# A change to a kernel

A Trainium2 kernel in raw Bass. Each change is traced through the code before it is run; then its result is given, and at the end why.

## The kernel

This version passes the check below. Parts that the changes do not touch are left out, as marked.

~~~python
from contextlib import ExitStack
import concourse.bass as bass
from concourse import mybir
F32 = mybir.dt.float32
BF16 = mybir.dt.bfloat16
I32 = mybir.dt.int32
ALU = mybir.AluOpType
ACT = mybir.ActivationFunctionType
AX = mybir.AxisListType
P = 128
D = 128
W = D + 1
EPS = 1e-5
BATCH = 7
SKIP = 1 << 17
DIGIT = 256
QUAD = 4
RING = 4
def graph_kernel(nc, x, src, dst, edge_weight, W_enc, b_enc, Wm1, bm1, Wm2, bm2, Wu, bu, gamma, beta,
                 W_out, b_out, W0, b0, W1, b1, fc0, bf0, fc1, bf1, out):
    N = x.shape[0]
    E = src.shape[0]
    T = -(-E // (P * 2 * BATCH)) * 2 * BATCH
    IT = T // (2 * BATCH)
    FULL = E // T
# ... lines 26 to 32 stand in the diff
    UNITS = -(-N // ROWS)
    LAST = N - ROWS
    assert T < DIGIT and N < DIGIT * DIGIT
    with ExitStack() as ctx:
        def sb(name, shape, dt=F32):
            return ctx.enter_context(nc.sbuf_tensor(name, shape, dt))
        def sem(name):
            return ctx.enter_context(nc.semaphore(name))
        def dram(name, shape):
            return nc.dram_tensor(name, shape, F32, kind="Internal").ap()
        msg_sum = dram("msg_sum", [TR, W])
        hop1 = dram("hop1", [TR, W])
        hop2 = dram("hop2", [TR, W])
# ... lines 46 to 51 left out
        before = sb("before", [P, P])
# ... lines 53 to 62 left out
        eps = sb("eps", [P, 1])
        zeros = sb("zeros", [P, ZROWS * W])
        nat = sb("nat", [P, 12, D])
        wT = sb("wT", [P, 9, D])
        gates = sb("gates", [P, 2, 64])
        cols = sb("cols", [P, 7])
        rows = sb("rows", [P, 7, D])
        bfs = sb("bfs", [P, 2])
# ... lines 71 to 75 left out
        raw = sb("raw", [P, 2, T], I32)
        raw_w = sb("raw_w", [P, T])
        edges = sb("edges", [P, T, 4])
# ... lines 79 to 83 left out
        class EdgeSet:
            def __init__(self, name):
                self.same = sb(f"{name}_same", [P, T])
                self.gat = sb(f"{name}_gat", [P, 2, T], I32)
                self.sca = sb(f"{name}_sca", [P, T], I32)
                self.hk = sb(f"{name}_hk", [P, 2])
                self.eq = sb(f"{name}_eq", [P, 4, P])
                self.widx = sb(f"{name}_widx", [P, 2], I32)
        by_dst_set = EdgeSet("dst")
        by_src_set = EdgeSet("src")
# ... lines 94 to 105 left out
        junk = sb("junk", [P, DIGIT])
# ... lines 107 to 111 left out
        st_gat = sb("st_gat", [P, 2, 2, BATCH], I32)
# ... lines 113 to 120 left out
        xin = sb("xin", [P, RING, QUAD, D])
        hin = sb("hin", [P, RING, QUAD, W])
        rin = sb("rin", [P, RING, QUAD, W])
# ... lines 124 to 139 stand in the diff
        s_load = sem("s_load")
        s_edge = sem("s_edge")
        s_fill = sem("s_fill")
        s_zero = sem("s_zero")
# ... lines 144 to 150 stand in the diff
        s_wm = sem("s_wm")
        s_wme = sem("s_wme")
# ... lines 153 to 155 left out
        def link(dve, ins):
            linked[0] += 1
            ins.then_inc(s_dve, 1)
            dve.wait_ge(s_dve, linked[0])
        s_waited = sem("s_waited")
        def own_wait(eng):
            eng.sem_inc(s_waited, 1)
# ... lines 163 to 165 left out
        class SortPass:
            def __init__(self, name):
                self.hot1 = sem(f"{name}_hot1")
                self.used1 = sem(f"{name}_used1")
                self.total = sem(f"{name}_total")
                self.based = sem(f"{name}_based")
                self.hot2 = sem(f"{name}_hot2")
                self.prefix = sem(f"{name}_prefix")
                self.ranked = sem(f"{name}_ranked")
                self.used2 = sem(f"{name}_used2")
                self.placed = sem(f"{name}_placed")
                self.staged = sem(f"{name}_staged")
                self.sent = [sem(f"{name}_sent{h}") for h in range(2)]
                self.loaded = sem(f"{name}_loaded")
                self.chain = sem(f"{name}_chain")
# ... lines 181 to 191 left out
        def make_hot(dve, target, digit, t):
            for j in range(BATCH):
                ins = dve.tensor_scalar(target[:, j, :], digits_b[:, :], digit[:, bass.ds(t + j, 1)], None,
# ... lines 195 to 235 left out
        def ranks_vector(dve, ph, i, h, first, low):
# ... lines 237 to 249 left out
            if low:
                done = i * 8 + h * 4
# ... lines 252 to 279 left out
        def sort_pool(pool, ph, target):
            pool.wait_ge(ph.placed, 2 * IT)
            def batch(i, h, first):
                t = i * (2 * BATCH) + h * BATCH
                if not first:
                    pool.wait_ge(ph.sent[h], i * (16 * BATCH))
                    own_wait(pool)
                pool.tensor_copy(pos[:, h, :], positions[:, bass.ds(t, BATCH)]).then_inc(ph.staged, 1)
                pool.tensor_copy(load4[:, h, :, :], edges[:, bass.ds(t, BATCH), :]).then_inc(ph.staged, 1)
                pool.wait_ge(ph.staged, i * 4 + 2 * h + 2)
                own_wait(pool)
                for j in range(BATCH):
                    pool.indirect_dma_start(
                        target, bass.IndirectOffsetOnAxis(ap=pos[:, h, j:j + 1], axis=0), load4[:, h, j, :],
                        None, bounds_check=P * T - 1, oob_is_err=False).then_inc(ph.sent[h], 16)
# ... lines 295 to 298 left out
                batch(i, 1, False)
        def sort_load(sp, ph, target):
# ... lines 301 to 314 stand in the diff
            link(dve, dve.tensor_scalar(tmp2[:, :], keyf[:, :], -1.0, head_row[:, 0:1], ALU.mult, ALU.add))
            link(dve, dve.tensor_tensor(tmp1[:, :], tmp1[:, :], tmp2[:, :], ALU.mult))
            link(dve, dve.tensor_tensor(tmp2[:, :], keyf[:, :], tmp1[:, :], ALU.add))
            link(dve, dve.scalar_tensor_tensor(out=tmp2[:, 0:T - 1], in0=es.same[:, 1:T], scalar=float(SKIP),
                                               in1=tmp2[:, 0:T - 1], op0=ALU.mult, op1=ALU.add))
            link(dve, dve.tensor_copy(tmp2[:, T - 1:T], tail_row[:, :]))
            link(dve, dve.tensor_copy(es.sca[:, :], tmp2[:, :]))
            link(dve, dve.tensor_copy(es.hk[:, 0:1], keyf[:, 0:1]))
# ... lines 323 to 351 stand in the diff
                self.sorting = sorting
                name = f"e{turn}"
                self.turn, self.es, self.table, self.gathers, self.layer = turn, es, table, gathers, layer
                self.n = BATCH * len(gathers)
                self.staged = sem(f"{name}_staged")
                self.gat = [sem(f"{name}_gat{h}") for h in range(2)]
                self.used = sem(f"{name}_used")
                if layer is not None:
                    self.turned = sem(f"{name}_turned")
                    self.copied = sem(f"{name}_copied")
                    self.mixed = sem(f"{name}_mixed")
                    self.added = sem(f"{name}_added")
                self.messages = sem(f"{name}_messages")
                self.chain = sem(f"{name}_chain")
                self.summed = sem(f"{name}_summed")
                self.sent = [sem(f"{name}_sent{h}") for h in range(2)]
                self.parts, self.joined, self.joinedc, self.stored = s_parts, s_joined, s_joinedc, s_stored
        def edge_pool(pool, ph):
            es = ph.es
            def gather(i, h, first):
                pool.wait_ge(ph.staged, i * 2 + h + 1)
                if not first:
                    pool.wait_ge(ph.used, i * 2 + h - 1)
                own_wait(pool)
                for g, (tab, row, c) in enumerate(ph.gathers):
                    for j in range(BATCH):
                        pool.indirect_dma_start(
                            got[:, h, g, j, 0:c], None, tab,
                            bass.IndirectOffsetOnAxis(ap=st_gat[:, h, g, j:j + 1], axis=0),
                            bounds_check=N - 1, oob_is_err=False).then_inc(ph.gat[h], 16)
# ... lines 382 to 404 left out
        def edge_tensor(pe, ph):
            es = ph.es
# ... lines 407 to 431 left out
            pe.wait_ge(ph.parts, 16 * (ph.turn + 1))
# ... lines 433 to 436 left out
            last.then_inc(ph.joined, 1)
# ... lines 438 to 440 left out
        def edge_scalar(act, ph):
            def batch(i, h, first):
                if ph.layer is not None:
                    for g in range(2):
# ... lines 445 to 447 left out
                        ins = act.activation(gT[:, g, :, :], turned[g], ACT.Copy).then_inc(ph.copied, 1)
                    act.wait_ge(ph.added, i * 2 + h + 1)
                    if not first:
                        act.wait_ge(ph.summed, i * 2 + h)
                    act.activation(msg[:, :, 0:D], pre[:, :, :], ACT.Relu).then_inc(ph.messages, 1)
                else:
                    act.wait_ge(ph.gat[h], i * (16 * ph.n) + 16 * ph.n)
                    if not first:
                        act.wait_ge(ph.summed, i * 2 + h)
                    for j in range(BATCH):
                        last = act.activation(msg[:, j, :], got[:, h, 0, j, :], ACT.Copy,
                                              scale=wcol[:, bass.ds(i * (2 * BATCH) + h * BATCH + j, 1)])
                    last.then_inc(ph.messages, 1)
            batch(0, 0, True)
            batch(0, 1, False)
# ... lines 463 to 474 stand in the diff
                    dve.wait_ge(ph.mixed, i * 2 + h + 1)
                    if not first:
                        dve.wait_ge(ph.messages, i * 2 + h)
                    dve.tensor_tensor(pre[:, :, :], mixed, ww[:, 7 * ph.layer + 2, :].unsqueeze(1)
                                      .to_broadcast([P, BATCH, D]), ALU.add).then_inc(ph.added, 1)
                dve.wait_ge(ph.messages, i * 2 + h + 1)
                dve.wait_ge(ph.gat[h], i * (16 * ph.n) + 16 * ph.n)
# ... lines 482 to 487 left out
                for j in range(BATCH):
                    last = run[:, 1 - h, BATCH - 1, :] if j == 0 else run[:, h, j - 1, :]
                    ins = dve.scalar_tensor_tensor(out=run[:, h, j, :], in0=last,
                                                   scalar=es.same[:, bass.ds(t + j, 1)], in1=msg[:, j, :],
                                                   op0=ALU.mult, op1=ALU.add)
                    ins.then_inc(ph.chain, 1)
                    dve.wait_ge(ph.chain, i * (2 * BATCH) + h * BATCH + j + 1)
                dve.sem_inc(ph.summed, 1)
                if ph.sorting is not None:
                    ranks_vector(dve, ph.sorting, i, h, i is 0, ph.layer == 0)
            link(dve, dve.memset(run[:, 1, BATCH - 1, :], 0.0))
            if ph.layer is not None:
# ... lines 500 to 507 stand in the diff
                batch(i, 0, False, True)
                batch(i, 1, False, True)
            batch(IT - 1, 0, False, False)
            batch(IT - 1, 1, False, False)
            dve.wait_ge(ph.joined, ph.turn + 1)
            dve.tensor_copy(merged[:, :, :], ps[:, 6, :].rearrange("p (b n) -> p b n", b=2)[:, :, 0:W])\
               .then_inc(ph.joinedc, 1)
        def edge_sync(sp, ph):
# ... lines 516 to 519 left out
            sp.wait_ge(ph.stored, 32 * (ph.turn + 1))
        class Unit:
            def __init__(self, i, c):
                self.round = i + c // RING
                self.slot = c % RING
                self.par = c % 2
                self.u = self.round * RING + self.slot
                self.looped = not isinstance(i, int)
                self.base = LAST if not self.looped and self.u == UNITS - 1 else self.u * ROWS
            def after(self, n):
                return self.looped or self.u >= n
        def in_step(eng, stages):
            depth = max(offset for offset, _ in stages)
            first = -(-depth // RING) + 1
            rounds = UNITS // RING
            def straight(steps):
                for s in steps:
                    for offset, stage in stages:
                        if 0 <= s - offset < UNITS:
                            stage(Unit(0, s - offset))
            straight(range(first * RING))
            with eng.Fori(first, rounds) as i:
                for k in range(RING):
                    for offset, stage in stages:
                        stage(Unit(i, k - offset))
            straight(range(rounds * RING, UNITS + depth))
        s_ab = [sem(f"s_ab{r}") for r in range(RING)]
        s_x = [sem(f"s_x{r}") for r in range(RING)]
        s_res = [sem(f"s_res{r}") for r in range(RING)]
        USES = [len(range(r, UNITS, RING)) for r in range(RING)]
        class DensePhase:
            def __init__(self, turn, a, b, target, layer, late_x, gated):
                name = f"d{turn}"
                self.a, self.b, self.target, self.layer, self.late_x = a, b, target, layer, late_x
                self.gated = gated
                self.turn = turn
                self.ab_before = 32 * (turn - 1)
                self.x_before = 16 * max(0, turn - 2)
                self.turned = sem(f"{name}_turned")
                self.copied = sem(f"{name}_copied")
                self.mixed = sem(f"{name}_mixed")
                if not gated:
                    self.stats = sem(f"{name}_stats")
# ... lines 563 to 569 stand in the diff
                    self.std2 = sem(f"{name}_std2")
                    self.recip2 = sem(f"{name}_recip2")
                    self.added = sem(f"{name}_added")
                if turn == 2:
                    self.turned2 = sem(f"{name}_turned2")
                    self.copied2 = sem(f"{name}_copied2")
# ... lines 576 to 588 stand in the diff
            def x_ready(self, t):
                return (t.round + 1) * 16 + self.x_before * USES[t.slot]
            def res_stored(self, t):
                return t.round * 16 + 16 * (self.turn - 1) * USES[t.slot]
        d1 = DensePhase(1, (x, xin, D), (msg_sum, rin, W), n1_table, 0, False, False)
        d2 = DensePhase(2, (n1_table, hin, D), (msg_sum, rin, W), x1_table, 1, (x, xin), False)
        d3 = DensePhase(3, (hop1, hin, W), (hop2, rin, W), out, None, (x1_table, xin), True)
        def node_rows(tab, base, c):
            return tab[bass.ds(base, ROWS), 0:c].rearrange("(p j) c -> p j c", j=QUAD)
        def dense_sync(sp, ph):
            def load(t):
                if t.after(RING):
                    sp.wait_ge(ph.turned, t.u * 2 - (RING - 1) * 2)
                    if ph.gated:
                        own_wait(sp)
                        sp.wait_ge(ph.degrees, t.u - (RING - 1))
                own_wait(sp)
                for tab, tile, c in (ph.a, ph.b):
                    sp.dma_start(tile[:, t.slot, :, 0:c], node_rows(tab, t.base, c)).then_inc(s_ab[t.slot], 16)
            def load_x(t):
                if t.after(RING):
                    sp.wait_ge(ph.added, t.u - (RING - 1))
                own_wait(sp)
                tab, tile = ph.late_x
                sp.dma_start(tile[:, t.slot, :, :], node_rows(tab, t.base, D)).then_inc(s_x[t.slot], 16)
            def store(t):
                sp.wait_ge(ph.done, t.u + 1)
                if not t.looped and t.u == UNITS - 1:
                    r = (UNITS - 2) % RING
                    sp.wait_ge(s_res[r], 16 * ph.turn * USES[r])
                own_wait(sp)
                sp.dma_start(node_rows(ph.target, t.base, D), res[:, t.slot, :, :]).then_inc(s_res[t.slot], 16)
            if ph.turn == 1:
                in_step(sp, [(0, load), (7, store)])
# ... lines 623 to 629 stand in the diff
            return ps[:, bank, :].rearrange("p (j e) -> p j e", j=QUAD)
        def turn_quad(pe, bank, tile):
# ... lines 632 to 637 stand in the diff
                if t.after(1):
                    pe.wait_ge(ph.copied, t.u * (2 if ph.gated else 3))
                turn_quad(pe, 0, ph.a[1][:, t.slot]).then_inc(ph.turned, 1)
                last = turn_quad(pe, 1, ph.b[1][:, t.slot])
                if not ph.gated:
                    last = pe.transpose(ps[0:QUAD, 2, 0:P], rin[:, t.slot, :, D], ident[:, :])
# ... lines 644 to 652 stand in the diff
                    pe.matmul(acc[:, j * P:(j + 1) * P], aT[:, t.par, 1, j, :], ww[:, 7 * ph.layer + 5, :],
                              start=False, stop=False, skip_group_check=True)
                pe.matmul(acc, cntT[0:5, t.par, :], bias5[:, ph.layer, :, :], start=False, stop=True,
                          skip_group_check=True).then_inc(ph.mixed, 1)
# ... lines 657 to 667 stand in the diff
                if t.after(1):
                    pe.wait_ge(ph.copied2, t.u)
                turn_quad(pe, 5, n2[:, t.par]).then_inc(ph.turned2, 1)
            def products2(t):
                pe.wait_ge(ph.copied2, t.u + 1)
                if t.after(2):
                    pe.wait_ge(ph.added, t.u - 1)
                acc = ps[:, 6 + t.par, :]
# ... lines 676 to 688 left out
        def dense_scalar(act, ph):
            def copies(t):
                for g in range(2):
# ... lines 692 to 694 left out
                    act.activation(aT[:, t.par, g, :, :], quad(g), ACT.Copy).then_inc(ph.copied, 1)
                if not ph.gated:
# ... lines 697 to 829 stand in the diff
        e2 = EdgePhase(2, by_src_set, hop1, [(x1_table, 1, D)], None, None)
        e3 = EdgePhase(3, by_src_set, hop2, [(hop1, 1, W)], None, None)
# ... lines 832 to 837 stand in the diff
                         (nat[:, 1:5, :].rearrange("p (l a) k -> p l (a k)", l=2), Wm1.rearrange("l o k -> o l k")),
# ... lines 839 to 852 left out
                         (rows[:, 6, 64:D], flat(fc1.rearrange("a b -> (a b)"), 64)),
                         (bfs[:, 0:1], flat(bf0, 1)), (bfs[:, 1:2], flat(bf1, 1))):
# ... lines 855 to 869 stand in the diff
            sort_load(sp, low_pass, by_low)
# ... lines 871 to 879 left out
        def _(pool):
# ... lines 881 to 897 left out
            pool.wait_ge(s_zero2, 16 * 2 * ZDMAS)
# ... lines 899 to 904 stand in the diff
            act.activation(wT[:, :, :], ps[:, 0:3, :].rearrange("p b n -> p (b n)")[:, 0:9 * D]
# ... lines 906 to 917 left out
        def _(pe):
# ... lines 919 to 930 left out
            for l in range(2):
                front = nat[:, 0, :] if l == 0 else scaleL[:, 0, :]
                shift = colsB[:, l, :]
# ... lines 934 to 940 left out
                product(7 * l + 6, [(colsB[:, 3 + l, :], ua)])
# ... lines 942 to 948 stand in the diff
            pe.wait_ge(high_pass.used1, 2 * IT)
            pe.sem_inc(high_pass.total, 1)
            dense_tensor(pe, d1)
# ... lines 952 to 967 stand in the diff
            dve.wait_ge(s_const, 5)
# ... lines 969 to 981 left out
            for l in range(2):
                last = dve.tensor_tensor(resid[:, l, :], ident[:, :], wT[:, 4 + 2 * l, :], ALU.add)
# ... lines 984 to 987 left out
            for l in range(2):
                link(dve, dve.tensor_tensor(bias5[:, l, :, :], ident[0:5, 0:QUAD].unsqueeze(2)
                                            .to_broadcast([5, QUAD, D]),
                                            ww[0:5, 7 * l + 6, :].unsqueeze(1).to_broadcast([5, QUAD, D]), ALU.mult))
# ... lines 992 to 1012 stand in the diff
            bases_vector(dve, low_pass, counts)
            edge_vector(dve, e0)
# ... lines 1015 to 1020 left out
            dve.wait_ge(high_pass.loaded, 16)
# ... lines 1022 to 1028 stand in the diff
_INS = ["x", "src", "dst", "edge_weight", "L0_gnn_W_enc", "L0_gnn_b_enc", "L0_gnn_Wm1", "L0_gnn_bm1",
        "L0_gnn_Wm2", "L0_gnn_bm2", "L0_gnn_Wu", "L0_gnn_bu", "L0_gnn_gamma", "L0_gnn_beta", "L0_gnn_W_out",
# ... lines 1031 to 1051 left out
~~~

## The check

Each version is built for the chip and then run in the instruction-level simulator with its race detector on. The run must end, and the outputs must be finite and agree with the reference within bounds. A version can fail by a data race, a semaphore race, a deadlock, NaN or inf, wrong values, a read of memory that it has not written, or a refusal by the build. The simulator fills memory that was never written with NaN and refuses most reads of bytes that still belong to an earlier tile. The race detector takes semaphore waits and drains, with what follows from them, as order. Queue order serves between TensorE's matmuls and transposes, except in the row-tile case below; on another engine it does not order a compute instruction's write after an earlier compute instruction's read, whatever the distance. It also counts as data races, when nothing orders them, two engines on one PSUM bank and 32-partition quadrant, reads included; two matmuls from different row tiles of one tiling mode into one bank and quadrant; and two Pool instructions in which different Q7 cores both read or both write the same 16 partitions, the cores being counted from each operand's start partition. A wait on an engine's compute instruction covers its earlier compute instructions. Most reads of SBUF or PSUM bytes last written under another tensor's name are refused, padding included.

## Change 1, to the kernel above

~~~diff
--- before.py
+++ after.py
@@ -26,7 +26,7 @@
     REST = E - FULL * T
     HEAD = N + 1
     TAIL = HEAD + P
-    ZROWS = 33
+    ZROWS = 16
     TR = -(-(TAIL + P) // (P * ZROWS)) * P * ZROWS
     ZDMAS = TR // (P * ZROWS)
     ROWS = QUAD * P
@@ -124,16 +124,19 @@
         res = sb("res", [P, RING, QUAD, D])
         aT = sb("aT", [P, 2, 2, QUAD, P])
         cntT = sb("cntT", [5, 2, P])
-        stats = sb("stats", [P, 2, 2, QUAD, 6])
-        mv = sb("mv", [P, 2, 2, QUAD, 2])
-        sd = sb("sd", [P, 2, 2, QUAD])
-        rstd = sb("rstd", [P, 2, 2, QUAD])
+        stats = sb("stats", [P, 2, RING, QUAD, 6])
+        mv = sb("mv", [P, 2, RING, QUAD, 2])
+        sd = sb("sd", [P, 2, RING, QUAD])
+        rstd = sb("rstd", [P, 2, RING, QUAD])
+        shift = sb("shift", [P, RING, QUAD])
         n2 = sb("n2", [P, 2, QUAD, D])
         n2T = sb("n2T", [P, 2, QUAD, P])
-        vout = sb("vout", [P, 2, QUAD, D])
+        vout = sb("vout", [P, RING, QUAD, D])
         dg = sb("dg", [P, RING, 4, QUAD, 2])
-        yy = sb("yy", [P, 2, 3, QUAD, D])
-        tt = sb("tt", [P, 2, 3, QUAD, 2])
+        yy = sb("yy", [P, RING, 2, QUAD, D])
+        tt = sb("tt", [P, RING, 3, QUAD, 2])
+        wfc = sb("wfc", [P, 2])
+        cfc = sb("cfc", [P, 2])
         b3f = sb("b3f", [1, 3, D])
         b3b = sb("b3b", [1, 3, QUAD, D], BF16)
         ps = ctx.enter_context(nc.psum_tensor("ps", [P, 8, 512], F32))
@@ -144,7 +147,6 @@
         s_zero2 = sem("s_zero2")
         s_c0 = sem("s_c0")
         s_const = sem("s_const")
-        s_constd = sem("s_constd")
         s_wt = sem("s_wt")
         s_wte = sem("s_wte")
         s_wd = sem("s_wd")
@@ -301,14 +303,9 @@
             for h in range(2):
                 sp.wait_ge(ph.sent[h], 16 * BATCH * IT)
             sp.dma_start(edges[:, :, :], target.rearrange("(p t) c -> p t c", t=T)).then_inc(ph.loaded, 16)
-        class SetPrep:
-            def __init__(self, name):
-                self.diag = sem(f"{name}_diag")
-                self.keys = sem(f"{name}_keys")
-                self.masked = sem(f"{name}_masked")
-                self.count = sem(f"{name}_count")
-        dst_prep, src_prep = SetPrep("dprep"), SetPrep("sprep")
-        def prep_vector(dve, es, ph):
+        prep_diag, prep_keys, prep_masked, prep_count = (sem("prep_diag"), sem("prep_keys"), sem("prep_masked"),
+                                                         sem("prep_count"))
+        def prep_vector(dve, es, turn):
             link(dve, dve.memset(es.same[:, 0:1], 0.0))
             link(dve, dve.tensor_tensor(es.same[:, 1:T], keyf[:, 0:T - 1], keyf[:, 1:T], ALU.is_equal))
             link(dve, dve.tensor_scalar(tmp1[:, :], keyf[:, :], keyf[:, 0:1], None, ALU.is_equal))
@@ -323,29 +320,29 @@
             link(dve, dve.tensor_copy(es.hk[:, 1:2], keyf[:, T - 1:T]))
             for b in range(2):
                 dve.tensor_scalar(merge_d[:, b, :], ident[:, :], es.hk[:, b:b + 1], None,
-                                  ALU.mult).then_inc(ph.diag, 1)
-            dve.wait_ge(ph.keys, 1)
+                                  ALU.mult).then_inc(prep_diag, 1)
+            dve.wait_ge(prep_keys, turn + 1)
             for a in range(2):
                 for b in range(2):
                     link(dve, dve.tensor_scalar(es.eq[:, 2 * a + b, :], ps[:, 6, b * P:(b + 1) * P],
                                                 es.hk[:, a:a + 1], None, ALU.is_equal))
                     earlier = upto if (a, b) == (0, 1) else before
                     dve.tensor_tensor(merge_f[:, 2 * a + b, :], es.eq[:, 2 * a + b, :], earlier[:, :],
-                                      ALU.mult).then_inc(ph.masked, 1)
-            dve.wait_ge(ph.count, 1)
+                                      ALU.mult).then_inc(prep_masked, 1)
+            dve.wait_ge(prep_count, turn + 1)
             link(dve, dve.tensor_scalar(merge_w[:, :], ps[:, 6, 2 * P:2 * P + 2], 0.0, float(SKIP), ALU.is_gt, ALU.mult))
             link(dve, dve.tensor_tensor(es.widx[:, :], merge_w[:, :], es.hk[:, :], ALU.add))
-        def prep_tensor(pe, es, ph):
-            pe.wait_ge(ph.diag, 2)
+        def prep_tensor(pe, es, turn):
+            pe.wait_ge(prep_diag, turn * 2 + 2)
             for b in range(2):
                 last = pe.matmul(ps[:, 6, b * P:(b + 1) * P], ones[:, :], merge_d[:, b, :], start=True, stop=True)
-            last.then_inc(ph.keys, 1)
-            pe.wait_ge(ph.masked, 4)
+            last.then_inc(prep_keys, 1)
+            pe.wait_ge(prep_masked, turn * 4 + 4)
             for b in range(2):
                 for a in range(2):
                     last = pe.matmul(ps[:, 6, 2 * P + b:2 * P + b + 1], merge_f[:, 2 * a + b, :], ones[:, 0:1],
                                      start=(a == 0), stop=(a == 1))
-            last.then_inc(ph.count, 1)
+            last.then_inc(prep_count, 1)
         s_parts, s_joined, s_joinedc, s_stored = sem("parts"), sem("joined"), sem("joinedc"), sem("stored")
         class EdgePhase:
             def __init__(self, turn, es, table, gathers, layer, sorting):
@@ -463,12 +460,14 @@
             with act.Fori(1, IT) as i:
                 batch(i, 0, False)
                 batch(i, 1, False)
+        def stage_gather(dve, ph, i, h):
+            t = i * (2 * BATCH) + h * BATCH
+            dve.tensor_copy(st_gat[:, h, 0:len(ph.gathers), :],
+                            ph.es.gat[:, 2 - len(ph.gathers):2, bass.ds(t, BATCH)]).then_inc(ph.staged, 1)
         def edge_vector(dve, ph):
             es = ph.es
             def stage(i, h):
-                t = i * (2 * BATCH) + h * BATCH
-                dve.tensor_copy(st_gat[:, h, 0:len(ph.gathers), :],
-                                es.gat[:, 2 - len(ph.gathers):2, bass.ds(t, BATCH)]).then_inc(ph.staged, 1)
+                stage_gather(dve, ph, i, h)
             def batch(i, h, first, ahead):
                 t = i * (2 * BATCH) + h * BATCH
                 if ph.layer is not None:
@@ -500,8 +499,9 @@
                 link(dve, dve.memset(msg[:, :, D:W], 1.0))
             elif ph.gathers[0][2] == D:
                 link(dve, dve.memset(got[:, :, 0, :, D:W], 1.0))
-            stage(0, 0)
-            stage(0, 1)
+            if ph.turn:
+                stage(0, 0)
+                stage(0, 1)
             batch(0, 0, True, True)
             batch(0, 1, False, True)
             with dve.Fori(1, IT - 1) as i:
@@ -563,7 +563,7 @@
                     self.var = sem(f"{name}_var")
                     self.std = sem(f"{name}_std")
                     self.recip = sem(f"{name}_recip")
-                    self.norm = sem(f"{name}_norm")
+                    self.shifted = sem(f"{name}_shifted")
                 if turn > 1:
                     self.stats2 = sem(f"{name}_stats2")
                     self.var2 = sem(f"{name}_var2")
@@ -576,13 +576,17 @@
                     self.mixed2 = sem(f"{name}_mixed2")
                 if gated:
                     self.degrees = sem(f"{name}_degrees")
+                    self.deg_chain = sem(f"{name}_deg_chain")
                     self.scaled = sem(f"{name}_scaled")
+                    self.gate_chain = sem(f"{name}_gate_chain")
                     self.gate = sem(f"{name}_gate")
                     self.gate_open = sem(f"{name}_gate_open")
-                    self.deg_chain = sem(f"{name}_deg_chain")
+                    self.biased = sem(f"{name}_biased")
+                    self.clipped = sem(f"{name}_clipped")
                     self.joined = sem(f"{name}_joined")
                     self.summed = sem(f"{name}_summed")
-                    self.ca = sem(f"{name}_ca")
+                else:
+                    self.norm = sem(f"{name}_norm")
                 self.done = self.norm if turn == 1 else sem(f"{name}_done")
             def ab_ready(self, t):
                 return (t.round + 1) * 32 + self.ab_before * USES[t.slot]
@@ -623,7 +627,7 @@
             elif ph.turn == 2:
                 in_step(sp, [(0, load), (5, load_x), (11, store)])
             else:
-                in_step(sp, [(0, load), (2, load_x), (8, store)])
+                in_step(sp, [(0, load), (4, load_x), (12, store)])
             for r in range(RING):
                 sp.wait_ge(s_res[r], 16 * ph.turn * USES[r])
         def quad(bank):
@@ -632,6 +636,10 @@
             for j in range(QUAD):
                 last = pe.transpose(quad(bank)[:, j, :], tile[:, j, 0:D], ident[:, :])
             return last
+        def gate_bank(t):
+            return (2, 7)[t.par]
+        def product_bank(ph, t):
+            return 3 + (t.par if ph.turn == 2 else t.slot)
         def dense_tensor(pe, ph):
             def transposes(t):
                 pe.wait_ge(s_ab[t.slot], ph.ab_ready(t))
@@ -644,9 +652,10 @@
                 last.then_inc(ph.turned, 1)
             def products(t):
                 pe.wait_ge(ph.copied, t.u * 3 + 3)
-                if t.after(2):
-                    pe.wait_ge(ph.norm, t.u - 1)
-                acc = ps[:, 3 + t.par, :]
+                keep = 2 if ph.turn == 2 else RING
+                if t.after(keep):
+                    pe.wait_ge(ph.norm, t.u - keep + 1)
+                acc = ps[:, product_bank(ph, t), :]
                 for j in range(QUAD):
                     pe.matmul(acc[:, j * P:(j + 1) * P], aT[:, t.par, 0, j, :], ww[:, 7 * ph.layer + 3, :],
                               start=(j == 0), stop=False, skip_group_check=True)
@@ -657,11 +666,14 @@
             def gated_products(t):
                 pe.wait_ge(ph.copied, t.u * 2 + 2)
                 if t.after(2):
-                    pe.wait_ge(ph.scaled, t.u - 1)
+                    pe.wait_ge(ph.gate, t.u - 1)
                 for j in range(QUAD):
                     for g in range(2):
-                        last = pe.matmul(ps[:, 3 + t.par, j * P + 64 * g:j * P + 64 * (g + 1)],
-                                         aT[:, t.par, g, j, :], gates[:, g, :], start=True, stop=True)
+                        pe.matmul(ps[:, product_bank(ph, t), j * P + 64 * g:j * P + 64 * (g + 1)],
+                                  aT[:, t.par, g, j, :], gates[:, g, :], start=True, stop=True)
+                        col = 2 * j + g
+                        last = pe.matmul(ps[:, gate_bank(t), col:col + 1], aT[:, t.par, g, j, :], wfc[:, g:g + 1],
+                                         start=True, stop=True)
                 last.then_inc(ph.mixed, 1)
             def transposes2(t):
                 pe.wait_ge(ph.norm, t.u + 1)
@@ -697,133 +709,159 @@
                     act.activation(cntT[0:QUAD, t.par, :], ps[0:QUAD, 2, 0:P], ACT.Copy).then_inc(ph.copied, 1)
             def deviation(t):
                 act.wait_ge(ph.var, t.u + 1)
-                act.activation(sd[:, 0, t.par, :], mv[:, 0, t.par, :, 1], ACT.Sqrt,
+                act.activation(sd[:, 0, t.slot, :], mv[:, 0, t.slot, :, 1], ACT.Sqrt,
                                bias=eps[:, 0:1]).then_inc(ph.std, 1)
             def copies2(t):
                 act.wait_ge(ph.turned2, t.u + 1)
                 if t.after(2):
                     act.wait_ge(ph.mixed2, t.u - 1)
                 act.activation(n2T[:, t.par, :, :], quad(5), ACT.Copy).then_inc(ph.copied2, 1)
-            def gates_(t):
+            def first_norm(t):
+                if ph.turn == 1:
+                    if t.after(RING):
+                        act.wait_ge(s_res[t.slot], ph.res_stored(t))
+                    target = res[:, t.slot]
+                else:
+                    if t.after(2):
+                        act.wait_ge(ph.turned2, t.u - 1)
+                    target = n2[:, t.par]
+                act.wait_ge(ph.shifted, t.u + 1)
+                for j in range(QUAD):
+                    last = act.activation(target[:, j, :], quad(product_bank(ph, t))[:, j, :], ACT.Identity,
+                                          bias=shift[:, t.slot, j:j + 1], scale=rstd[:, 0, t.slot, j:j + 1])
+                last.then_inc(ph.norm, 1)
+            def open_gates(t):
+                if t.par == 0:
+                    return
                 act.wait_ge(ph.gate, t.u + 1)
-                act.activation(tt[:, t.par, 1, :, :], tt[:, t.par, 0, :, :], ACT.Sigmoid).then_inc(ph.gate_open, 1)
+                for slot in (t.slot - 1, t.slot):
+                    act.activation(tt[:, slot, 1, :, :], tt[:, slot, 0, :, :], ACT.Sigmoid).then_inc(ph.gate_open, 1)
+            def clip(t):
+                act.wait_ge(ph.biased, t.u + 1)
+                act.activation(yy[:, t.slot, 0], yy[:, t.slot, 1], ACT.Relu).then_inc(ph.clipped, 1)
             def deviation2(t):
                 act.wait_ge(ph.var2, t.u + 1)
-                act.activation(sd[:, 1, t.par, :], mv[:, 1, t.par, :, 1], ACT.Sqrt,
+                act.activation(sd[:, 1, t.slot, :], mv[:, 1, t.slot, :, 1], ACT.Sqrt,
                                bias=eps[:, 0:1]).then_inc(ph.std2, 1)
+            def deviations2(t):
+                if t.par == 0:
+                    return
+                act.wait_ge(ph.var2, t.u + 1)
+                for slot in (t.slot - 1, t.slot):
+                    act.activation(sd[:, 1, slot, :], mv[:, 1, slot, :, 1], ACT.Sqrt,
+                                   bias=eps[:, 0:1]).then_inc(ph.std2, 1)
             if ph.turn == 1:
-                in_step(act, [(0, copies), (2, deviation)])
+                in_step(act, [(0, copies), (2, deviation), (3, first_norm)])
             elif ph.turn == 2:
-                in_step(act, [(0, copies), (2, deviation), (4, copies2), (6, deviation2)])
+                in_step(act, [(0, copies), (3, first_norm), (2, deviation), (4, copies2), (6, deviation2)])
             else:
-                in_step(act, [(0, copies), (2, gates_), (3, deviation2)])
+                in_step(act, [(0, copies), (3, open_gates), (4, clip), (7, deviations2)])
         def dense_vector(dve, ph):
             def moments(k, t, value, s_stats, s_var):
                 for j in range(QUAD):
-                    last = dve.bn_stats(stats[:, k, t.par, j, :], value[:, j, :])
+                    last = dve.bn_stats(stats[:, k, t.slot, j, :], value[:, j, :])
                 last.then_inc(s_stats, 1)
                 dve.wait_ge(s_stats, t.u + 1)
                 own_wait(dve)
                 for j in range(QUAD):
-                    last = dve.bn_aggr(mv[:, k, t.par, j, :], stats[:, k, t.par, j, :])
+                    last = dve.bn_aggr(mv[:, k, t.slot, j, :], stats[:, k, t.slot, j, :])
                 last.then_inc(s_var, 1)
-            def normalise(k, t, value, target, s_recip):
-                dve.reciprocal(rstd[:, k, t.par, :], sd[:, k, t.par, :]).then_inc(s_recip, 1)
-                dve.wait_ge(s_recip, t.u + 1)
-                for j in range(QUAD):
-                    last = dve.tensor_scalar(target[:, j, :], value[:, j, :], mv[:, k, t.par, j, 0:1],
-                                             rstd[:, k, t.par, j:j + 1], ALU.subtract, ALU.mult)
-                return last
             def first_moments(t):
                 dve.wait_ge(ph.mixed, t.u + 1)
-                moments(0, t, quad(3 + t.par), ph.stats, ph.var)
-            def first_norm(t):
-                if ph.turn == 1:
-                    if t.after(RING):
-                        dve.wait_ge(s_res[t.slot], ph.res_stored(t))
-                    target = res[:, t.slot]
-                else:
-                    if t.after(2):
-                        dve.wait_ge(ph.turned2, t.u - 1)
-                    target = n2[:, t.par]
+                moments(0, t, quad(product_bank(ph, t)), ph.stats, ph.var)
+            def first_scales(t):
                 dve.wait_ge(ph.std, t.u + 1)
-                normalise(0, t, quad(3 + t.par), target, ph.recip).then_inc(ph.norm, 1)
+                dve.reciprocal(rstd[:, 0, t.slot, :], sd[:, 0, t.slot, :]).then_inc(ph.recip, 1)
+                dve.wait_ge(ph.recip, t.u + 1)
+                dve.scalar_tensor_tensor(out=shift[:, t.slot, :], in0=mv[:, 0, t.slot, :, 0], scalar=-1.0,
+                                         in1=rstd[:, 0, t.slot, :], op0=ALU.mult, op1=ALU.mult)\
+                   .then_inc(ph.shifted, 1)
             def residual(t):
                 dve.wait_ge(s_x[t.slot], ph.x_ready(t))
                 dve.wait_ge(ph.mixed2, t.u + 1)
-                if t.after(2):
-                    dve.wait_ge(ph.done, t.u - 1)
-                dve.tensor_tensor(vout[:, t.par, :, :], quad(6 + t.par), xin[:, t.slot, :, :],
+                if t.after(RING):
+                    dve.wait_ge(ph.done, t.u - RING + 1)
+                dve.tensor_tensor(vout[:, t.slot, :, :], quad(6 + t.par), xin[:, t.slot, :, :],
                                   ALU.add).then_inc(ph.added, 1)
                 dve.wait_ge(ph.added, t.u + 1)
-                moments(1, t, vout[:, t.par], ph.stats2, ph.var2)
+                moments(1, t, vout[:, t.slot], ph.stats2, ph.var2)
             def last_norm(t):
                 if t.after(RING):
                     dve.wait_ge(s_res[t.slot], ph.res_stored(t))
                 dve.wait_ge(ph.std2, t.u + 1)
-                normalise(1, t, vout[:, t.par], res[:, t.slot], ph.recip2).then_inc(ph.done, 1)
-            DEGREE_STEPS, GATE_STEPS = 5, 3
-            def step(t, steps, signal, n, ins):
-                ins.then_inc(signal, 1)
-                dve.wait_ge(signal, t.u * steps + n)
+                dve.reciprocal(rstd[:, 1, t.slot, :], sd[:, 1, t.slot, :]).then_inc(ph.recip2, 1)
+                dve.wait_ge(ph.recip2, t.u + 1)
+                for j in range(QUAD):
+                    last = dve.tensor_scalar(res[:, t.slot, j, :], vout[:, t.slot, j, :], mv[:, 1, t.slot, j, 0:1],
+                                             rstd[:, 1, t.slot, j:j + 1], ALU.subtract, ALU.mult)
+                last.then_inc(ph.done, 1)
+            TINY = 1.1754944e-38
             def degrees(t):
                 dve.wait_ge(s_ab[t.slot], ph.ab_ready(t))
                 deg = dg[:, t.slot]
-                dve.tensor_copy(deg[:, 0, :, 0], hin[:, t.slot, :, D])
-                step(t, DEGREE_STEPS, ph.deg_chain, 1, dve.tensor_copy(deg[:, 0, :, 1], rin[:, t.slot, :, D]))
-                step(t, DEGREE_STEPS, ph.deg_chain, 2,
-                     dve.tensor_scalar(deg[:, 1], deg[:, 0], 0.0, None, ALU.is_gt))
-                step(t, DEGREE_STEPS, ph.deg_chain, 3,
-                     dve.tensor_tensor(deg[:, 2], deg[:, 0], deg[:, 1], ALU.mult))
-                step(t, DEGREE_STEPS, ph.deg_chain, 4,
-                     dve.scalar_tensor_tensor(out=deg[:, 3], in0=deg[:, 2], scalar=1.0, in1=deg[:, 1],
-                                              op0=ALU.add, op1=ALU.subtract))
-                step(t, DEGREE_STEPS, ph.deg_chain, 5, dve.reciprocal(deg[:, 0], deg[:, 3]))
-                dve.tensor_tensor(deg[:, 2], deg[:, 0], deg[:, 1], ALU.mult).then_inc(ph.degrees, 1)
-            def wide(row):
-                return rows[:, row, :].unsqueeze(1).to_broadcast([P, QUAD, D])
+                for g, tile in enumerate((hin, rin)):
+                    last = dve.tensor_scalar(deg[:, 0, :, g], tile[:, t.slot, :, D], TINY, None, ALU.max)
+                last.then_inc(ph.deg_chain, 1)
+                dve.wait_ge(ph.deg_chain, t.u * 2 + 1)
+                dve.reciprocal(deg[:, 1], deg[:, 0]).then_inc(ph.deg_chain, 1)
+                dve.wait_ge(ph.deg_chain, t.u * 2 + 2)
+                dve.scalar_tensor_tensor(out=deg[:, 2], in0=deg[:, 0], scalar=TINY, in1=deg[:, 1], op0=ALU.is_gt,
+                                         op1=ALU.mult).then_inc(ph.degrees, 1)
             def halves(v):
                 return v.rearrange("p j (g c) -> p (j g) c", g=2)
             def each(v):
                 return v.rearrange("p j g -> p (j g)").unsqueeze(2).to_broadcast([P, 2 * QUAD, 64])
             def hops(t):
-                y = yy[:, t.par]
                 dve.wait_ge(ph.degrees, t.u + 1)
                 dve.wait_ge(ph.mixed, t.u + 1)
-                if t.after(2):
-                    dve.wait_ge(ph.joined, t.u - 1)
-                dve.tensor_tensor(halves(y[:, 0]), ps[:, 3 + t.par, :].rearrange("p (m c) -> p m c", c=64),
+                if t.after(RING):
+                    dve.wait_ge(ph.summed, t.u - RING + 1)
+                dve.tensor_tensor(halves(yy[:, t.slot, 0]),
+                                  ps[:, product_bank(ph, t), :].rearrange("p (m c) -> p m c", c=64),
                                   each(dg[:, t.slot, 2]), ALU.mult).then_inc(ph.scaled, 1)
-                dve.wait_ge(ph.scaled, t.u + 1)
-                step(t, GATE_STEPS, ph.ca, 1, dve.tensor_tensor(y[:, 1], y[:, 0], wide(5), ALU.add))
-                step(t, GATE_STEPS, ph.ca, 2, dve.tensor_tensor(y[:, 0], y[:, 1], wide(6), ALU.mult))
-                step(t, GATE_STEPS, ph.ca, 3,
-                     dve.tensor_reduce(tt[:, t.par, 2].rearrange("p j g -> p (j g)"), halves(y[:, 0]), AX.X,
-                                       ALU.add))
-                dve.tensor_tensor(tt[:, t.par, 0], tt[:, t.par, 2],
-                                  bfs[:, :].unsqueeze(1).to_broadcast([P, QUAD, 2]), ALU.add).then_inc(ph.gate, 1)
+                dve.tensor_tensor(tt[:, t.slot, 2].rearrange("p j g -> p (j g)"),
+                                  ps[:, gate_bank(t), 0:2 * QUAD],
+                                  dg[:, t.slot, 2].rearrange("p j g -> p (j g)"), ALU.mult)\
+                   .then_inc(ph.gate_chain, 1)
+                dve.wait_ge(ph.gate_chain, t.u + 1)
+                dve.tensor_tensor(tt[:, t.slot, 0], tt[:, t.slot, 2],
+                                  cfc[:, :].unsqueeze(1).to_broadcast([P, QUAD, 2]), ALU.add).then_inc(ph.gate, 1)
+            def gate_negative(t):
+                dve.wait_ge(ph.clipped, t.u + 1)
+                dve.wait_ge(ph.gate_open, t.u + 1)
+                dve.scalar_tensor_tensor(out=halves(yy[:, t.slot, 1]), in0=halves(yy[:, t.slot, 1]), scalar=0.0,
+                                         in1=each(tt[:, t.slot, 1]), op0=ALU.min, op1=ALU.mult)\
+                   .then_inc(ph.joined, 1)
             def join(t):
-                y = yy[:, t.par]
-                dve.wait_ge(s_x[t.slot], ph.x_ready(t))
-                dve.scalar_tensor_tensor(out=y[:, 2], in0=y[:, 1], scalar=0.0, in1=xin[:, t.slot], op0=ALU.max,
-                                         op1=ALU.add).then_inc(ph.added, 1)
-                dve.wait_ge(ph.gate_open, t.u + 1)
-                dve.scalar_tensor_tensor(out=halves(y[:, 0]), in0=halves(y[:, 1]), scalar=0.0,
-                                         in1=each(tt[:, t.par, 1]), op0=ALU.min, op1=ALU.mult)\
-                   .then_inc(ph.joined, 1)
                 dve.wait_ge(ph.joined, t.u + 1)
                 dve.wait_ge(ph.added, t.u + 1)
-                if t.after(2):
-                    dve.wait_ge(ph.done, t.u - 1)
-                dve.tensor_tensor(vout[:, t.par], y[:, 2], y[:, 0], ALU.add).then_inc(ph.summed, 1)
+                if t.after(RING):
+                    dve.wait_ge(ph.done, t.u - RING + 1)
+                dve.tensor_tensor(vout[:, t.slot], yy[:, t.slot, 0], yy[:, t.slot, 1], ALU.add)\
+                   .then_inc(ph.summed, 1)
                 dve.wait_ge(ph.summed, t.u + 1)
-                moments(1, t, vout[:, t.par], ph.stats2, ph.var2)
+                moments(1, t, vout[:, t.slot], ph.stats2, ph.var2)
             if ph.turn == 1:
-                in_step(dve, [(2, first_moments), (3, first_norm)])
+                in_step(dve, [(3, first_scales), (2, first_moments)])
             elif ph.turn == 2:
-                in_step(dve, [(2, first_moments), (3, first_norm), (6, residual), (7, last_norm)])
+                in_step(dve, [(3, first_scales), (2, first_moments), (7, last_norm), (6, residual)])
             else:
-                in_step(dve, [(0, degrees), (2, hops), (3, join), (4, last_norm)])
+                in_step(dve, [(0, degrees), (2, hops), (9, last_norm), (5, gate_negative), (6, join)])
+        def dense_pool(pool, ph):
+            def bias(t):
+                pool.wait_ge(ph.scaled, t.u + 1)
+                own_wait(pool)
+                pool.tensor_tensor(yy[:, t.slot, 1], yy[:, t.slot, 0],
+                                   rows[:, 5, :].unsqueeze(1).to_broadcast([P, QUAD, D]),
+                                   ALU.add).then_inc(ph.biased, 1)
+            def add_x(t):
+                pool.wait_ge(s_x[t.slot], ph.x_ready(t))
+                own_wait(pool)
+                pool.wait_ge(ph.clipped, t.u + 1)
+                own_wait(pool)
+                pool.tensor_tensor(yy[:, t.slot, 0], yy[:, t.slot, 0], xin[:, t.slot], ALU.add)\
+                    .then_inc(ph.added, 1)
+            in_step(pool, [(3, bias), (5, add_x)])
         zeros_b = sb("zeros_b", [P, 2 * DIGIT], BF16)
         e0 = EdgePhase(0, by_dst_set, msg_sum, [(x, 0, D), (x, 1, D)], 0, low_pass)
         e1 = EdgePhase(1, by_dst_set, msg_sum, [(n1_table, 0, D), (n1_table, 1, D)], 1, high_pass)
@@ -832,6 +870,11 @@
         block = ctx.enter_context(nc.Block())
         @block.sync
         def _(sp):
+            sp.wait_ge(s_fill, 4)
+            for t, s in ((raw[:, 0, :], src), (raw[:, 1, :], dst), (raw_w[:, :], edge_weight)):
+                sp.dma_start(t[0:FULL, :], s[0:FULL * T].rearrange("(p t) -> p t", t=T)).then_inc(s_edge, 16)
+                sp.dma_start(t[FULL:FULL + 1, 0:REST], s[FULL * T:E].rearrange("(a t) -> a t", a=1))\
+                  .then_inc(s_edge, 16)
             n = 0
             for t, s in ((nat[:, 0, :], W_enc), (nat[:, 9, :], W_out),
                          (nat[:, 10:12, :], Wm2.rearrange("l o k -> o l k")),
@@ -855,15 +898,15 @@
                 sp.dma_start(t, s).then_inc(s_load, 16)
                 n += 1
             assert n == LOADS + 1
-            sp.wait_ge(s_fill, 3)
-            for t, s in ((raw[:, 0, :], src), (raw[:, 1, :], dst), (raw_w[:, :], edge_weight)):
-                sp.dma_start(t[0:FULL, :], s[0:FULL * T].rearrange("(p t) -> p t", t=T)).then_inc(s_edge, 16)
-                sp.dma_start(t[FULL:FULL + 1, 0:REST], s[FULL * T:E].rearrange("(a t) -> a t", a=1))\
-                  .then_inc(s_edge, 16)
-            for k, tab in enumerate((msg_sum, hop1, hop2)):
-                v = tab.rearrange("(p a j) c -> p a (j c)", p=P, j=ZROWS)
-                for a in range(ZDMAS):
-                    sp.dma_start(v[:, a, :], zeros[:, :]).then_inc(s_zero if k == 0 else s_zero2, 16)
+            def zero(tab, a, signal):
+                sp.dma_start(tab.rearrange("(p a j) c -> p a (j c)", p=P, j=ZROWS)[:, a, :], zeros[:, :])\
+                  .then_inc(signal, 16)
+            for a in range(ZDMAS):
+                zero(msg_sum, a, s_zero)
+            for a in range(ZDMAS):
+                sp.wait_ge(e0.summed, a + 2)
+                zero(hop1, a, s_zero2)
+                zero(hop2, a, s_zero2)
             edge_sync(sp, e0)
             dense_sync(sp, d1)
             sp.sem_inc(s_whole, 1)
@@ -899,6 +942,7 @@
             edge_pool(pool, e2)
             pool.wait_ge(s_whole, 3)
             edge_pool(pool, e3)
+            dense_pool(pool, d3)
         @block.scalar
         def _(act):
             act.wait_ge(s_wt, 1)
@@ -942,7 +986,7 @@
             product(14, [(scaleL[:, 1, :], wT[:, 8, :])])
             product(15, [(colsB[:, 2, :], wT[:, 8, :])]).then_inc(s_wm, 1)
             pe.wait_ge(s_wdone, 1)
-            prep_tensor(pe, by_dst_set, dst_prep)
+            prep_tensor(pe, by_dst_set, 0)
             totals_tensor(pe, low_pass)
             bases_tensor(pe, low_pass)
             edge_tensor(pe, e0)
@@ -952,16 +996,25 @@
             bases_tensor(pe, high_pass)
             edge_tensor(pe, e1)
             dense_tensor(pe, d2)
-            prep_tensor(pe, by_src_set, src_prep)
+            prep_tensor(pe, by_src_set, 1)
             edge_tensor(pe, e2)
             edge_tensor(pe, e3)
             dense_tensor(pe, d3)
         @block.vector
         def _(dve):
-            dve.memset(zeros[:, :], 0.0).then_inc(s_constd, 1)
+            dve.memset(zeros[:, :], 0.0).then_inc(s_fill, 1)
             dve.memset(raw[:, 0, :], N).then_inc(s_fill, 1)
             dve.memset(raw[:, 1, :], N).then_inc(s_fill, 1)
             dve.memset(raw_w[:, :], 0.0).then_inc(s_fill, 1)
+            dve.wait_ge(s_edge, 16 * 6)
+            link(dve, dve.memset(edges[:, :, 3], 0.0))
+            link(dve, dve.tensor_copy(edges[:, :, 0], raw[:, 0, :]))
+            link(dve, dve.tensor_scalar(edges[:, :, 1], raw[:, 1, :], float(N - 1), None, ALU.min))
+            link(dve, dve.tensor_copy(edges[:, :, 2], raw_w[:, :]))
+            for k in range(2):
+                link(dve, dve.tensor_scalar(by_dst_set.gat[:, k, :], raw[:, k, :], float(N - 1), None, ALU.min))
+            for h in range(2):
+                stage_gather(dve, e0, 0, h)
             dve.memset(eps[:, :], EPS)
             dve.memset(zeros_b[:, :], 0.0)
             dve.memset(cntT[:, :, :], 1.0)
@@ -992,21 +1045,21 @@
                 link(dve, dve.scalar_tensor_tensor(
                     out=bias5[:, l, :, :], in0=ww[0:5, 7 * l + 4, :].unsqueeze(1).to_broadcast([5, QUAD, D]),
                     scalar=ident[0:5, QUAD:QUAD + 1], in1=bias5[:, l, :, :], op0=ALU.mult, op1=ALU.add))
+            for g in range(2):
+                half = slice(64 * g, 64 * (g + 1))
+                link(dve, dve.tensor_tensor_reduce(junk[:, 0:64], gates[:, g, :], rows[:, 6, half], 1.0, 0.0,
+                                                   ALU.mult, ALU.add, wfc[:, g:g + 1]))
+                link(dve, dve.tensor_tensor_reduce(junk[:, 0:64], rows[:, 5, half], rows[:, 6, half], 1.0, 0.0,
+                                                   ALU.mult, ALU.add, cfc[:, g:g + 1]))
+            link(dve, dve.tensor_tensor(cfc[:, :], cfc[:, :], bfs[:, :], ALU.add))
             link(dve, dve.tensor_copy(b3f[:, 0, :], ww[0:1, 15, :]))
             for k in range(3):
                 link(dve, dve.tensor_copy(b3b[:, k, :, :], b3f[:, k, :].unsqueeze(1).to_broadcast([1, QUAD, D])))
                 if k < 2:
                     link(dve, dve.tensor_tensor(b3f[:, k + 1, :], b3f[:, k, :], b3b[:, k, 0, :], ALU.subtract))
             dve.sem_inc(s_wdone, 1)
-            dve.wait_ge(s_edge, 16 * 6)
-            link(dve, dve.memset(edges[:, :, 3], 0.0))
-            link(dve, dve.tensor_copy(edges[:, :, 0], raw[:, 0, :]))
-            link(dve, dve.tensor_scalar(edges[:, :, 1], raw[:, 1, :], float(N - 1), None, ALU.min))
-            link(dve, dve.tensor_copy(edges[:, :, 2], raw_w[:, :]))
-            for k in range(2):
-                link(dve, dve.tensor_scalar(by_dst_set.gat[:, k, :], raw[:, k, :], float(N - 1), None, ALU.min))
             link(dve, dve.tensor_copy(keyf[:, :], raw[:, 1, :]))
-            prep_vector(dve, by_dst_set, dst_prep)
+            prep_vector(dve, by_dst_set, 0)
             digits(dve, digit_next, 8)
             digits(dve, digit_f, 0)
             totals_vector(dve, low_pass)
@@ -1022,7 +1075,7 @@
             link(dve, dve.tensor_copy(keyf[:, :], edges[:, :, 0]))
             link(dve, dve.tensor_copy(by_src_set.gat[:, 1, :], edges[:, :, 1]))
             link(dve, dve.tensor_copy(wcol[:, :], edges[:, :, 2]))
-            prep_vector(dve, by_src_set, src_prep)
+            prep_vector(dve, by_src_set, 1)
             edge_vector(dve, e2)
             edge_vector(dve, e3)
             dense_vector(dve, d3)
~~~

### Trace

1. Hunks in order.
- ZROWS 33 to 16: `zeros`, TR, ZDMAS.
- `stats`, `mv`, `sd`, `rstd`, `vout`, `yy`, `tt` indexed by slot (RING = 4); new `shift`, `wfc`, `cfc`.
- `s_constd` dropped; the `zeros` memset now counts on `s_fill`.
- Prep semaphores shared by both turns.
- `stage_gather` split out; e0 staged early.
- DensePhase semaphores: `shifted`, `gate_chain`, `biased`, `clipped` added; `ca` dropped; `norm` only when not gated.
- d3 sync offsets become 0, 4, 12.
- Product banks 3 + slot in turns 1 and 3, 3 + par in turn 2; gate banks 2 and 7.
- `first_norm` moves to ScalarE; gates and square roots run in pairs; new ScalarE `clip`.
- DVE stages rewritten and reordered; new `dense_pool`.
- Edge loads and edge preparation moved to the front; hop tables zeroed during e0.
- `wfc` and `cfc` computed with `tensor_tensor_reduce`.

2. Space. `zeros` shrinks by 17*129*4 = 8772 bytes. `vout` grows by 4096, `yy` by 4096 (12288 to 16384), `stats` by 384, `tt` by 192, `mv` by 128, `sd`, `rstd` and `shift` by 64 each, `wfc` and `cfc` by 16 together. That is 9104, so the net is +332 bytes per partition. The full total cannot be formed from the printed lines. Semaphores: one plus four removed, two for `shifted`, net two for the gated phase, so one fewer overall.

3. Start-up. `sp.wait_ge(s_fill, 4)` is met by the first four DVE memsets, including `zeros`, so both raw loads and zero stores follow their fills. DVE then waits `s_edge` at 96, the full count of six DMAs. `stage_gather(dve, e0, 0, h)` reads `gat` after a linked write and raises `e0.staged` to 2. `if ph.turn:` skips the second staging, so the count is not doubled.

4. Does `sp.wait_ge(e0.summed, a + 2)` block e0? The `msg_sum` zero stores are issued before it, and `summed` comes from gathers and DVE sums; the hop tables are not needed there. The largest threshold is ZDMAS + 1 against a total of 2*IT. N and E are not printed, so that comparison stays unresolved. `pool.wait_ge(s_zero2, 16 * 2 * ZDMAS)` matches the two stores per trip.

5. Prep counts. Turn 0: diag 2, keys 1, masked 4, count 1. Turn 1 waits for 4, 2, 8 and 2. Each threshold equals all increments issued so far, so no wait is met early.

6. d1, products into banks 3 to 6. Unit u waits `norm >= u - 3`, so unit u-4 has been normalised, and `norm` follows `shifted`, which follows the moments: both readers of the bank are covered. For unit 3, first into bank 6, the DVE copy of `merged` must be over. The sync engine waits for `ph.stored` before the d1 loads and PE waits on `s_ab`, which appears to order it; the lines tying the store to `joinedc` are left out. Which bank holds the high-pass totals is also left out.

7. d1 slot reuse. DVE writes `rstd[:, 0, slot]` and `shift` for u at step u+3. At step u+2 it waited for `mixed` of u, which PE gave after `norm` of u-4, so ScalarE's reads are over. ScalarE rewrites `sd` after having waited for `shifted` of u-4. The Identity activation takes [P,1] scale and bias pointers, which ACTIVATE allows, and x*rstd - mean*rstd is the same value as before.

8. d2. `first_norm(u)` is at ScalarE step u+3, after `copies(u+3)`. PE products of u+2 need that `norm`; with transposes listed first in PE's step, nothing cycles. The PE stage list is left out. `residual(u)` waits `done >= u - 3`; unit u-4 finished at DVE step u+3, while `residual(u)` is at step u+6. That threshold is met by an earlier step.

9. The same own-engine test for d3 on DVE. The stage list is `[(0, degrees), (2, hops), (9, last_norm), (5, gate_negative), (6, join)]`, and `in_step` issues stages in list order within each step. `join(u)` waits `done >= u - 3`: `last_norm(u-4)` is at step u+5 and `join(u)` at u+6. This one holds.

10. `hops(t)`: does its reuse wait on `yy` refer to something already issued? The lines are `if t.after(RING): dve.wait_ge(ph.summed, t.u - RING + 1)`. The only printed increment of `d3.summed` is in `join`: `...ALU.add).then_inc(ph.summed, 1)`, also on DVE.
- Steps 2 to 5: hops(0) to hops(3), no wait, since `after(4)` is false. No join has run, because join's offset is 6.
- Step 6: degrees(6); hops(4), with `after(4)` true and threshold 4 - 4 + 1 = 1; last_norm(-3) skipped; gate_negative(1); join(0).
So hops(4) waits for `summed >= 1` while the value is 0. The increment belongs to join(0), which stands later in the same step on the same DVE stream.

11. Could another party raise it? `d3.summed` is made in DensePhase under its own name, apart from EdgePhase's `summed`. Pool raises `biased` and `added`; ScalarE raises `gate_open`, `clipped`, `std2` and `copied`; PE's printed gated stage raises `mixed`. None touches `summed`. Could step 6 be skipped? `first` is ceil(9/4) + 1 = 4, so the straight part covers steps 0 to 15 and includes it; unit 4 exists because the loop over `rounds` from 4 needs far more than five units. The general case agrees: at step s, hops(s-2) needs join(s-6), and join(s-6) is issued after it in that step. The earlier form waited on `joined` at u-1 with join at offset 3 and parity buffers: hops(2) at step 4 needed join(0) of step 3, which closed.

12. Effect of the block. DVE stops at hops(4). `scaled` stays at 4, so Pool's bias(4) stops; `gate` stays at 4, so PE's gated_products(6), wanting 5, stops; `done` never rises and the sync engine's stores wait for ever.

13. Remaining places. ScalarE `open_gates` returns on even units and serves pairs, so an odd UNITS would leave the last unit unserved; N is not printed. Gate banks: PE waits `gate >= u - 1`, covering the reads of unit u-2. `wfc` is dotted from `gates` and row 6, and `cfc` adds bias and `bfs`, which agrees algebraically with the old gate. The wait covering those loads is left out. Pool operands are all SBUF, so its lack of a PSUM port does not matter.

14. Weighing. The unseen lines leave small doubts in steps 4, 6 and 8, none of which shows a fault. The self-wait in step 10 needs no timing: it holds on every schedule as soon as d3 reaches DVE step 6. The forecast is a deadlock in d3, with the vector engine waiting in hops(4) on `summed`, which only its own later join(0) can raise.

Verdict before the run: it deadlocks (chance of passing: 3 in 100).

### Result

The version deadlocked.

~~~text
DeadlockException: Deadlock detected!
simulate(): machine quiescent with 43 timeline(s) still parked — deadlock:
  core 0 I-2529: parked on SemWait { wait: SyncWait { sync_type: semaphore, id: 201, ant_name: Some("d3_scaled"), wait_mode: sem_ge_imm, wait_value: Some(5), wait_reg: None }, receive_overhead_ns: 8 }
  core 0 I-3772: parked on SemWait { wait: SyncWait { sync_type: semaphore, id: 191, ant_name: Some("d3_turned"), wait_mode: sem_ge_imm, wait_value: Some(17), wait_reg: None }, receive_overhead_ns: 4 }
  core 0 I-5908: parked on SemWait { wait: SyncWait { sync_type: semaphore, id: 203, ant_name: Some("d3_gate"), wait_mode: sem_ge_imm, wait_value: Some(5), wait_reg: None }, receive_overhead_ns: 29 }
[cut]
~~~

## Trying a fix

Step 10 found it: `hops(4)` waits on `summed` ahead of `join(0)`. The message shows followers from step 12: Pool's `bias(4)` on `d3_scaled` 5, PE's `gated_products(6)` on `d3_gate` 5, ScalarE's `copies(8)` on `d3_turned` 17. The vector engine's line is cut.

~~~diff
--- before.py
+++ after.py
@@ -847,5 +847,5 @@
                 in_step(dve, [(3, first_scales), (2, first_moments), (7, last_norm), (6, residual)])
             else:
-                in_step(dve, [(0, degrees), (2, hops), (9, last_norm), (5, gate_negative), (6, join)])
+                in_step(dve, [(0, degrees), (6, join), (2, hops), (9, last_norm), (5, gate_negative)])
         def dense_pool(pool, ph):
             def bias(t):
~~~

At each step `join(u-4)` now precedes `hops(u)`. Its `joined` comes from the previous step's `gate_negative(u-4)`; its `added` needs `clip(u-4)`, behind `open_gates(u-3)`, hence at most `hops(u-3)`. `last_norm(u-8)` has already raised `done`. The four-slot reuse guard stays, and neither space nor counts change. The remaining risk is an odd UNITS, which would strand the paired ScalarE stages, or a race hidden by the deadlock. Chance of passing: 84 in 100.

The patched version passed the check.

The run confirms that the reorder removes the self-wait and that nothing behind it fails this check; no chip ran the patched version. `hops` now queues behind `join` in each step, which its guard needs; `last_norm` and `gate_negative` queue behind `join` there too, which the guard does not ask for. "followers from step 12" is too broad: `copies(8)` is not in that step, and its wait stands on left-out lines, so it was a guess. "At most `hops(u-3)`" is also wrong: Pool issues `bias(u-2)` before `add_x(u-4)` in one step, and `bias(u-2)` waits for `hops(u-2)`. That `hops` stands two DVE steps before `join(u-4)`, so the new order still holds.

## Why change 1 failed

The deciding rule comes from the code: one stream cannot pass a wait that needs an increment which only that stream issues, and issues later. Before the change the stage that raised the awaited count ran a whole step ahead of the reuse, so list order did not matter. The slot guard on `yy` stays. A chip would hang as well (not run); the Trainium skill's page on debugging hangs lists unsatisfiable semaphore waits as a cause.

The trace in hindsight. The forecast was right. Step 10 decided it, by setting the wait against the stage order within one step; step 11 closed other sources of `summed`, and step 12's counts of `scaled` and `gate` agree with the message. The end of step 12 is wrong about the sync engine: it never reaches a store, because at its step 10 `load_x(6)` waits for `added` 3, and Pool, stopped in `bias(4)`, leaves that count at 2. Steps 4, 6, 8 and 13 left doubts resting on unprinted lines or sizes: the `e0.summed` thresholds, the bank holding the high-pass totals, the PE stage list, an odd UNITS, and the loads before `wfc`. The patched version keeps all those lines and passes, so none fails this check at its sizes.

To carry over. When a software pipeline's buffer-reuse wait is moved to a semaphore raised by a later stage of the same engine, run the first step at which the wait is active: with a ring of 4 and stage offsets 2 and 6, both fall in one step, so the raising stage must stand earlier in the list.
